# A change to a kernel

A Trainium2 kernel in Tile for eight cores. Each change is traced through the code before it is run; then its result is given, and at the end why.

## The inputs

From the reference program:

~~~python
kernel_name = 'mk_decoder_postln_d1_seqx_r8_10b8e0'
~~~

The reference program's inputs, by name, type and shape, before any split over the cores:

~~~text
x: bfloat16 [16, 128, 256]
ctx_512: bfloat16 [16, 128, 64]
L0_attn_W_in: bfloat16 [9248, 256]
L0_attn_conv_w: bfloat16 [512, 1, 4]
L0_attn_conv_b: bfloat16 [512]
L0_attn_A_log: bfloat16 [32]
L0_attn_D_param: bfloat16 [512]
L0_attn_dt_bias: bfloat16 [32]
L0_attn_W_out: bfloat16 [256, 512]
L0_ffn_gate: bfloat16 [8, 256]
L0_ffn_expert_bias: bfloat16 [8]
L0_ffn_w1: bfloat16 [8, 128, 256]
L0_ffn_w2: bfloat16 [8, 256, 128]
L0_ffn_w3: bfloat16 [8, 128, 256]
L0_ffn_shared_w1: bfloat16 [128, 256]
L0_ffn_shared_w2: bfloat16 [256, 128]
L0_ffn_shared_w3: bfloat16 [128, 256]
~~~

## The kernel

This version passes the check below.

~~~python
import numpy as np
import ml_dtypes
import concourse.bass as bass
import concourse.tile as tile
from concourse import mybir
BF = mybir.dt.bfloat16
F32 = mybir.dt.float32
ACTF = mybir.ActivationFunctionType
ALU = mybir.AluOpType
AX = mybir.AxisListType
ALL8 = ("core_a", "core_b", "hbm")
GROUPS = [list(range(8))]
BIG = -30000.0
def input_shard_spec():
    return {
        "L0_attn_conv_w": (ALL8, None, None),
        "L0_attn_conv_b": (ALL8,),
        "L0_attn_A_log": (ALL8,),
        "L0_attn_D_param": (ALL8,),
        "L0_attn_dt_bias": (ALL8,),
    }
def _bf(a):
    return np.ascontiguousarray(np.asarray(a, dtype=np.float32).astype(ml_dtypes.bfloat16))
def _constants():
    k = np.arange(128)
    ident = np.eye(128)
    decl = np.zeros((128, 128))
    decl[:64, :64] = np.eye(64)
    decl[:64, 64:] = np.eye(64)
    for a in range(2):
        decl[64 + 3 * a : 67 + 3 * a, 64 * a : 64 * a + 64] = 1
    decr = np.zeros((128, 2, 192))
    kk, ll = np.meshgrid(np.arange(64), np.arange(64), indexing="ij")
    m = np.where(ll < kk, BIG, 0.0)
    decr[:64, :, 0:64] = m[:, None, :]
    decr[:64, :, 64:128] = m[:, None, :]
    for p in range(2):
        for s in range(3):
            decr[70 + 2 * s + p, p, 64:192] = -1
            decr[76 + 2 * s + p, p, 0:64] = -1
    g = (k // 8) % 4
    maskq = (g[:, None] == np.arange(4)[None, :]).astype(np.float32)
    nsel = -((k % 32)[:, None] == np.arange(4)[None, :]).astype(np.float32)
    nsel = np.repeat(nsel[:, :, None], 128, axis=2).reshape(128, 512)
    big = np.concatenate([4 * ident, decl, decr.reshape(128, 384), maskq, nsel], axis=1)
    tri = (k[:, None] <= k[None, :]).astype(np.float32)
    tri = np.ascontiguousarray(np.concatenate([tri[:, 64:128], tri], axis=1))
    return _bf(ident), _bf(big), tri
def kernel(tc, ins, outs):
    nc = tc.nc
    out = outs[0]
    x = ins["x"]
    W = ins["L0_attn_W_in"]
    cid, cbig, ctri = _constants()
    d_id = nc.inline_tensor(cid, "c_id")
    d_big = nc.inline_tensor(cbig, "c_big")
    d_tri = nc.inline_tensor(ctri, "c_tri")
    NCB = cbig.shape[1]
    scr = nc.dram_tensor("scr", [3, 64, 192], BF)
    from contextlib import ExitStack
    with ExitStack() as es:
        P = es.enter_context(tc.sbuf_pool(name="persist", bufs=1))
        WK = es.enter_context(tc.sbuf_pool(name="work", bufs=2))
        PPH = es.enter_context(tc.psum_pool(name="pph", bufs=5))
        PSY = es.enter_context(tc.psum_pool(name="psy", bufs=1))
        PTL = es.enter_context(tc.psum_pool(name="ptl", bufs=2))
        def mk(pool, nm):
            def f(dt=F32):
                return pool.tile([128, 512 if dt == F32 else 1024], dt, name=nm, tag=nm)
            return f
        pph, ptl = mk(PPH, "phps"), mk(PTL, "tlps")
        cnt = [0]
        def evac(o, i):
            cnt[0] += 1
            if cnt[0] % 2:
                nc.scalar.copy(o, i)
            else:
                nc.vector.tensor_copy(o, i)
        idt = P.tile([128, 128], BF, name="idt")
        cst = P.tile([128, NCB], BF, name="cst")
        tri = P.tile([128, 192], F32, name="tri")
        xT = [P.tile([128, 2, 1024], BF, name=f"xT{h}") for h in range(2)]
        wB = P.tile([128, 4, 256], BF, name="wB")
        wC = P.tile([128, 4, 256], BF, name="wC")
        wv = P.tile([64, 256], BF, name="wv")
        wg = P.tile([68, 256], BF, name="wg")
        xown = P.tile([128, 2, 256], BF, name="xown")
        ctx = P.tile([128, 2, 64], BF, name="ctx")
        cw = P.tile([128, 4], BF, name="cw")
        dcol = P.tile([128, 1], BF, name="dcol")
        cbL = P.tile([128, 128], BF, name="cbL")
        ones = P.tile([128, 512], BF, name="ones")
        dtb = P.tile([128, 4], BF, name="dtb")
        alog = P.tile([128, 4], BF, name="alog")
        ebias = P.tile([128, 8], BF, name="ebias")
        gn = P.tile([8, 256], BF, name="gn")
        woT = P.tile([128, 4, 256], BF, name="woT")
        w1T = P.tile([128, 2, 1152], BF, name="w1T")
        w3T = P.tile([128, 2, 1152], BF, name="w3T")
        w2T = P.tile([128, 9, 256], BF, name="w2T")
        nc.gpsimd.dma_start(idt[:], d_id[:, :])
        pid = nc.scalar.partition_id()
        xf = x.rearrange("b l d -> (b l) d")
        T = nc.sync.dma_start_transpose
        T(xT[0][:], xf[0:1024, :])
        nc.scalar.dma_start(wg[0:64, :], W[bass.ds(pid * 64 + 512, 64), :])
        nc.scalar.dma_start(wg[64:68, :], W[bass.ds(pid * 4 + 9216, 4), :])
        nc.scalar.dma_start(
            wC[:], W[bass.ds(pid * 512 + 5120, 512), :].rearrange("(h n) d -> n h d", h=4)
        )
        nc.scalar.dma_start(
            wB[:], W[bass.ds(pid * 512 + 1024, 512), :].rearrange("(h n) d -> n h d", h=4)
        )
        nc.scalar.dma_start(wv[:], W[bass.ds(pid * 64, 64), :])
        T(xT[1][:], xf[1024:2048, :])
        T(w1T[:, :, 0:1024], ins["L0_ffn_w1"].rearrange("e h d -> (e h) d"))
        T(w1T[:, :, 1024:1152], ins["L0_ffn_shared_w1"][:, :])
        T(w3T[:, :, 0:1024], ins["L0_ffn_w3"].rearrange("e h d -> (e h) d"))
        T(w3T[:, :, 1024:1152], ins["L0_ffn_shared_w3"][:, :])
        T(w2T[:, 0:8, :].rearrange("h e d -> h (e d)"), ins["L0_ffn_w2"].rearrange("e d h -> (e d) h"))
        T(w2T[:, 8, :], ins["L0_ffn_shared_w2"][:, :])
        T(woT[:], ins["L0_attn_W_out"][:, :])
        def own_loads():
            spid = nc.sync.partition_id()
            for t in range(2):
                nc.sync.dma_start(xown[:, t, :], x[bass.ds(spid + 8 * t, 1), :, :].rearrange("o l d -> (o l) d"))
                nc.sync.dma_start(
                    ctx[:, t, :], ins["ctx_512"][bass.ds(spid + 8 * t, 1), :, :].rearrange("o l d -> (o l) d")
                )
        nc.gpsimd.dma_start(cst[:], d_big[:, :])
        nc.gpsimd.dma_start(dtb[:], ins["L0_attn_dt_bias"][:].unsqueeze(0).to_broadcast([128, 4]))
        nc.gpsimd.dma_start(alog[:], ins["L0_attn_A_log"][:].unsqueeze(0).to_broadcast([128, 4]))
        nc.gpsimd.dma_start(tri[:], d_tri[:, :])
        cwd = ins["L0_attn_conv_w"].rearrange("c o k -> c (o k)")
        dpd = ins["L0_attn_D_param"][:].unsqueeze(1)
        cbd = ins["L0_attn_conv_b"][:].unsqueeze(0)
        nc.vector.memset(cbL[:], 0.0)
        nc.vector.memset(ones[:], 1.0)
        mhalf = P.tile([128, 1], F32, name="mhalf")
        nc.vector.memset(mhalf[:], -0.5)
        nc.gpsimd.dma_start(cw[:], cwd.unsqueeze(0).to_broadcast([2, 64, 4]))
        nc.gpsimd.dma_start(dcol[:], dpd.unsqueeze(0).to_broadcast([2, 64, 1]))
        nc.gpsimd.dma_start(cbL[0:1, :], cbd.unsqueeze(1).to_broadcast([1, 2, 64]))
        nc.scalar.preload_act_table_set("natural_log_exp_and_others")
        idn = idt[:]
        id4 = cst[:, 0:128]
        decl_c = cst[:, 128:256]
        decr_c = cst[:, 256:640].rearrange("k (p l) -> k p l", p=2)
        maskq = cst[:, 640:644]
        nsel = cst[:, 644:1156].rearrange("k (g t) -> k g t", g=4)
        decL = P.tile([128, 16, 2, 64], BF, name="decL")
        decR = P.tile([128, 2, 16, 192], BF, name="decR")
        Mt = [P.tile([128, 2, 256], BF, name=f"Mt{i}") for i in range(4)]
        for m in Mt:
            nc.vector.memset(m[:, :, 0:64], 0.0)
        V1 = [P.tile([128, 8, 2, 32], BF, name=f"V1_{h}") for h in range(2)]
        V2 = [P.tile([128, 8, 2, 32], BF, name=f"V2_{h}") for h in range(2)]
        vT = [P.tile([128, 4, 131], BF, name=f"vT{h}") for h in range(2)]
        for h in range(2):
            nc.vector.memset(V1[h][:], 0.0)
            nc.vector.memset(V2[h][:], 0.0)
            nc.vector.memset(vT[h][:, :, 0:3], 0.0)
        nc.gpsimd.tensor_copy(
            decL[0:82].rearrange("k i a m -> k i (a m)"),
            decl_c[0:82].unsqueeze(1).to_broadcast([82, 16, 128]),
        )
        for p in range(2):
            nc.gpsimd.tensor_copy(
                decR[0:82, p], decr_c[0:82, p].unsqueeze(1).to_broadcast([82, 16, 192])
            )
        nA = P.tile([128, 4], F32, name="nA")
        nc.scalar.activation(nA[:], alog[:], ACTF.Exp)
        nc.vector.tensor_scalar(nA[:], nA[:], -1.0, None, ALU.mult)
        dg = P.tile([128, 4, 128], BF, name="dg")
        DD = P.tile([128, 128], BF, name="DD")
        WT = P.tile([128, 2, 8, 128], BF, name="WT")
        WvT = P.tile([128, 2, 64], BF, name="WvT")
        WgT = P.tile([128, 2, 68], BF, name="WgT")
        def wtrans():
            for c, src in ((1, wC), (0, wB)):
                pt = pph(BF)
                for kt in range(2):
                    for hd in range(4):
                        q = (kt * 4 + hd) * 128
                        nc.tensor.transpose(pt[:, q : q + 128], src[:, hd, kt * 128 : kt * 128 + 128], idn)
                pv = pt[:].rearrange("p (k h n) -> p k h n", k=2, h=4)
                if c:
                    nc.vector.tensor_copy(WT[:, :, 4:8, :], pv)
                else:
                    nc.scalar.copy(WT[:, :, 0:4, :], pv)
            pt = ptl(BF)
            ptv = pt[:, 0:128].rearrange("p (k c) -> p k c", k=2)
            for kt in range(2):
                nc.tensor.transpose(ptv[:, kt, :], wv[:, kt * 128 : kt * 128 + 128], idn[0:64, 0:64])
            nc.vector.tensor_copy(WvT[:], ptv)
        def wgtrans():
            pt = ptl(BF)
            ptv = pt[:, 0:136].rearrange("p (k c) -> p k c", k=2)
            for kt in range(2):
                nc.tensor.transpose(ptv[:, kt, :], wg[:, kt * 128 : kt * 128 + 128], idn[0:68, 0:68])
            nc.vector.tensor_copy(WgT[:], ptv)
        graw = P.tile([128, 16, 64], BF, name="graw")
        dts = P.tile([128, 16, 4], F32, name="dts")
        def gates(g):
            gp = ptl()
            gpv = gp[:].rearrange("p (i c) -> p i c", i=4)
            for i in range(4):
                for kt in range(2):
                    o = (4 * (g % 2) + i) * 128
                    nc.tensor.matmul(
                        gpv[:, i, 0:68], xT[g // 2][:, kt, o : o + 128], WgT[:, kt, :],
                        start=(kt == 0), stop=(kt == 1),
                    )
            nc.vector.tensor_tensor(
                dts[:, 4 * g : 4 * g + 4, :], gpv[:, :, 64:68],
                dtb[:].unsqueeze(1).to_broadcast([128, 4, 4]), ALU.add,
            )
            nc.scalar.copy(graw[:, 4 * g : 4 * g + 4, :], gpv[:, :, 0:64])
        softd = {}
        sp = P.tile([128, 64], F32, name="sp")
        ld = P.tile([128, 2, 16, 2], F32, name="ld")
        S = P.tile([64, 3, 192], BF, name="S")
        r1 = P.tile([64, 192], F32, name="r1")
        def softplus():
            dtf = dts[:].rearrange("p s h -> p (s h)")
            nc.vector.scalar_tensor_tensor(sp[:], dtf, -1.0, dtf, ALU.mult, ALU.min)
            nc.scalar.activation(sp[:], sp[:], ACTF.Exp)
            softd["ln"] = nc.scalar.activation(sp[:], sp[:], ACTF.Ln, bias=1.0)
            nc.vector.scalar_tensor_tensor(sp[:], dtf, 0.0, sp[:], ALU.max, ALU.add)
            nc.vector.tensor_tensor(
                ld[:].rearrange("t p i a -> t i p a"),
                sp[:].rearrange("t (i p a) -> t i p a", p=2, a=2),
                nA[:].rearrange("t (p a) -> t p a", p=2).unsqueeze(1).to_broadcast([128, 16, 2, 2]),
                ALU.mult,
            )
        def cumsum():
            cp = ptl()
            nc.tensor.matmul(
                cp[0:64, 0:192], ld[:].rearrange("t p i a -> t (p i a)"), tri[:], start=True, stop=True
            )
            nc.vector.tensor_copy(S[:, 0, :], cp[0:64, 0:192])
            nc.vector.tensor_tensor(r1[:], cp[0:64, 0:192], S[:, 0, :], ALU.subtract)
            nc.vector.tensor_copy(S[:, 1, :], r1[:])
            nc.vector.tensor_tensor(r1[:], r1[:], S[:, 1, :], ALU.subtract)
            nc.vector.tensor_copy(S[:, 2, :], r1[:])
            nc.gpsimd.dma_start(scr.rearrange("s q l -> q s l"), S[:])
            sL = scr.rearrange("s (p r) l -> (s p) r l", p=2)
            sR = scr.rearrange("s (q a) l -> a s q l", a=2)
            Rv = decR[:].rearrange("k p i l -> k (p i) l")
            Lv = decL[:].rearrange("k i a m -> k (i a) m")
            for a in range(2):
                nc.sync.dma_start(Rv[64 + 3 * a : 67 + 3 * a], sR[a])
            nc.sync.dma_start(Lv[70:76], sL[:, :, 64:128])
            nc.sync.dma_start(Lv[76:82], sL[:, :, 128:192])
        nc.gpsimd.dma_start(gn[:], ins["L0_ffn_gate"][:, :])
        nc.gpsimd.dma_start(ebias[:], ins["L0_ffn_expert_bias"][:].unsqueeze(0).to_broadcast([128, 8]))
        for k in range(4):
            nc.vector.tensor_scalar(dg[:, k, :], idn, cw[:, k : k + 1], None, ALU.mult)
        nc.vector.tensor_scalar(DD[:], idn, dcol[:], None, ALU.mult)
        bcs = {}
        vss = {}
        def bcproj(g):
            h, q = g // 2, g % 2
            for hd in range(4):
                t = P.tile([128, 2, 512], BF, name=f"bc{g}_{hd}")
                for c in range(2):
                    pb = pph()
                    for kt in range(2):
                        nc.tensor.matmul(
                            pb[:], WT[:, kt, c * 4 + hd, :], xT[h][:, kt, q * 512 : q * 512 + 512],
                            start=(kt == 0), stop=(kt == 1),
                        )
                    evac(t[:, c, :], pb[:])
                bcs[g, hd] = t
                yield
        gs = P.tile([128, 16, 64], BF, name="gs")
        gth = P.tile([128, 16, 64], BF, name="gth")
        ysend = [P.tile([128, 8, 64], BF, name=f"ysend{h}") for h in range(2)]
        yrecv = [P.tile([128, 8, 64], BF, name=f"yrecv{h}") for h in range(2)]
        ypsd = {}
        def vconv(h):
            vp = pph()
            for q in range(2):
                for kt in range(2):
                    nc.tensor.matmul(
                        vp[64 * q : 64 * q + 64, :], WvT[:, kt, :],
                        xT[h][:, kt, 512 * q : 512 * q + 512],
                        start=(kt == 0), stop=(kt == 1),
                    )
            yield
            nc.scalar.copy(vT[h][:, :, 3:131], vp[:].rearrange("p (i t) -> p i t", i=4))
            cv = pph()
            nc.tensor.matmul(cv[:], cbL[:], ones[:], start=True, stop=False)
            for k in range(4):
                nc.tensor.matmul(
                    cv[:], dg[:, k, :], vT[h][:, :, k : k + 128], start=False, stop=(k == 3)
                )
            yield
            vth = WK.tile([128, 512], BF, name="vth")
            vs = vss[h] = P.tile([128, 4, 128], BF, name=f"vs{h}")
            with tc.issue_after(softd["ln"].ins):
                nc.scalar.activation(vth[:], cv[:], ACTF.Tanh, scale=0.5)
            nc.vector.scalar_tensor_tensor(
                vs[:].rearrange("p i t -> p (i t)"), vth[:], 1.0, cv[:], ALU.add, ALU.mult
            )
            yield
            vtp = pph(BF)
            for i in range(4):
                nc.tensor.transpose(vtp[:, i * 128 : i * 128 + 128], vs[:, i, :], idn)
            vv = vtp[:, 0:512].rearrange("p (i q r a c) -> p a q i r c", i=4, q=2, r=2, a=2)
            for q in range(2):
                sl = slice(4 * q, 4 * q + 4)
                nc.scalar.copy(V1[h][0:64, sl, :, 0:16], vv[0:64, 0, q])
                nc.vector.tensor_copy(V1[h][64:128, sl, :, 16:32], vv[0:64, 1, q])
                nc.scalar.copy(V2[h][0:64, sl, :, 0:16], vv[64:128, 0, q])
                nc.vector.tensor_copy(V2[h][64:128, sl, :, 16:32], vv[64:128, 1, q])
        mi = [0]
        def slots(h):
            vs = vss[h]
            hs = slice(8 * h, 8 * h + 8)
            with tc.issue_after(softd["ln"].ins):
                nc.scalar.activation(gth[:, hs], graw[:, hs], ACTF.Tanh, scale=0.5)
            nc.vector.scalar_tensor_tensor(gs[:, hs], gth[:, hs], 1.0, graw[:, hs], ALU.add, ALU.mult)
            yps = PSY.tile([128, 512], F32, name="yps", tag="yps")
            yq = yps[:].rearrange("p (q i c) -> p q i c", q=2, i=4)
            yv = yps[:].rearrange("p (s c) -> p s c", s=8)
            for i in range(4):
                nc.tensor.matmul(
                    yq[:, :, i, :], vs[:, i, :], DD[:], start=(i == 0), stop=False,
                    skip_group_check=True,
                )
            def ymm(sl, M):
                for p in range(2):
                    last = sl == 7 and p == 1
                    nc.tensor.matmul(
                        yv[:, sl, 32 * p : 32 * p + 32], M[:, p, 128:256], V1[h][:, sl, p, :],
                        start=False, stop=False, skip_group_check=True,
                    )
                    nc.tensor.matmul(
                        yv[:, sl, 32 * p : 32 * p + 32], M[:, p, 0:128], V2[h][:, sl, p, :],
                        start=False, stop=last, skip_group_check=True,
                    )
            prev = []
            for n in range(4):
                cur = []
                decs = []
                for sl in (2 * n, 2 * n + 1):
                    slot = 8 * h + sl
                    dp = pph()
                    nc.tensor.matmul(
                        dp[:, 0:384], decL[0:82, slot].rearrange("k a m -> k (a m)"),
                        decR[0:82, :, slot, :], start=True, stop=True,
                    )
                    dec = WK.tile([128, 2, 192], BF, name="dec", bufs=4)
                    nc.scalar.activation(
                        dec[:], dp[:, 0:384].rearrange("p (r l) -> p r l", r=2), ACTF.Exp
                    )
                    decs.append(dec)
                for sl in (2 * n, 2 * n + 1):
                    slot = 8 * h + sl
                    g = slot // 4
                    o = 128 * (slot % 4)
                    cb = pph()
                    for p in range(2):
                        for a in range(2):
                            b = bcs[g, 2 * p + a]
                            ps = slice(64 * a, 64 * a + 64)
                            nc.tensor.matmul(
                                cb[ps, p * 192 : p * 192 + 64], b[:, 0, o + 64 : o + 128],
                                b[:, 1, o + 64 : o + 128], start=True, stop=True,
                            )
                            nc.tensor.matmul(
                                cb[ps, p * 192 + 64 : p * 192 + 192], b[:, 0, o : o + 64],
                                b[:, 1, o : o + 128], start=True, stop=True,
                            )
                    M = Mt[mi[0] % 4]
                    mi[0] += 1
                    nc.vector.tensor_tensor(
                        M[:, :, 64:256], cb[:, 0:384].rearrange("p (r l) -> p r l", r=2),
                        decs[sl - 2 * n][:], ALU.mult,
                    )
                    cur.append((sl, M))
                yield
                for a in prev:
                    ymm(*a)
                prev = cur
                yield
            for a in prev:
                ymm(*a)
            nc.vector.tensor_tensor(ysend[h][:], yv, gs[:, 8 * h : 8 * h + 8, :], ALU.mult)
        def a2a(h):
            with tc.collective(replica_groups=GROUPS, shared_outs=[yrecv[h][:]], sems=1) as cc:
                (rs,) = cc.sems
                inc = cc.remote_dma_broadcast_einops(
                    yrecv[h][:], ysend[h][:], remote_sem=rs, rearrange="R p S c -> S p R c"
                )
                cc.wait_inc(rs, inc, acquire=[yrecv[h][:]])
        mrep = [P.tile([128, 2, 4, 32], BF, name=f"mrep{t}") for t in range(2)]
        for t in range(2):
            nc.gpsimd.memset(mrep[t][:], 0.0)
        def layernorm(src, dst, eps):
            st = WK.tile([128, 6], F32, name="st")
            mv = WK.tile([128, 2], F32, name="mv")
            nc.vector.bn_stats(st[:], src)
            nc.vector.bn_aggr(mv[:], st[:])
            nc.vector.tensor_scalar(mv[:, 1:2], mv[:, 1:2], eps, None, ALU.add)
            nc.gpsimd.tensor_tensor(mv[:, 1:2], mv[:, 1:2], mhalf[:], ALU.pow)
            nc.vector.tensor_scalar(dst, src, mv[:, 0:1], mv[:, 1:2], ALU.subtract, ALU.mult)
        ebh = P.tile([128, 8], F32, name="ebh")
        nc.vector.tensor_scalar(ebh[:], ebias[:], 0.5, None, ALU.add)
        osend = [P.tile([128, 256], BF, name=f"osend{h}") for h in range(2)]
        oall = [P.tile([128, 8, 256], BF, name=f"oall{h}") for h in range(2)]
        def tail(t, ps):
            yT = WK.tile([128, 4, 128], BF, name="yT")
            yr = yrecv[t][:].rearrange("p s c -> p (s c)")
            ap_ = ps()
            nc.tensor.matmul(ap_[:, 0:256], id4, xown[:, t, :], start=True, stop=False)
            pt = ps(BF)
            for c in range(4):
                nc.tensor.transpose(pt[:, c * 128 : c * 128 + 128], yr[:, c * 128 : c * 128 + 128], idn)
            nc.scalar.copy(yT[:], pt[:, 0:512].rearrange("p (c t) -> p c t", c=4))
            yield
            for c in range(4):
                nc.tensor.matmul(ap_[:, 0:256], yT[:, c, :], woT[:, c, :], start=False, stop=(c == 3))
            yield
            x1 = WK.tile([128, 256], BF, name="x1")
            layernorm(ap_[:, 0:256], x1[:], 16e-5)
            yield
            pt = ps(BF)
            for i in range(2):
                nc.tensor.transpose(pt[:, i * 128 : i * 128 + 128], x1[:, i * 128 : i * 128 + 128], idn)
            qT = WK.tile([128, 2, 128], BF, name="qT")
            nc.scalar.copy(qT[:], pt[:, 0:256].rearrange("p (i t) -> p i t", i=2))
            yield
            ex = WK.tile([128, 32, 128], BF, name="ex")
            mT = WK.tile([128, 2, 128], BF, name="mT")
            def fwd(i, j):
                pb = ps()
                r = slice(32 * j, 32 * j + 32)
                nc.tensor.matmul(
                    pb[:], qT[r, i, :], kblk[r, t, i].rearrange("p g t -> p (g t)"),
                    start=True, stop=True,
                )
                nc.vector.tensor_reduce(
                    mrep[t][:, i, j, 0:4], pb[:].rearrange("p (h t) -> p h t", h=4), AX.X, ALU.max
                )
            def mtr(i):
                pt = ps(BF)
                nc.tensor.transpose(pt[:, 0:128], mrep[t][:, i].rearrange("p j h -> p (j h)"), idn)
                nc.vector.tensor_copy(mT[:, i], pt[:, 0:128])
            def bwd(i, js):
                pbs = [ps() for _ in js]
                for g in range(4):
                    for j, pb in zip(js, pbs):
                        r = slice(32 * j, 32 * j + 32)
                        nc.tensor.matmul(
                            pb[:, g * 128 : g * 128 + 128], kblk[r, t, i, g], qT[r, i, :],
                            start=(g == 0), stop=False, skip_group_check=True,
                        )
                for g in range(4):
                    for j, pb in zip(js, pbs):
                        r = slice(32 * j, 32 * j + 32)
                        nc.tensor.matmul(
                            pb[:, g * 128 : g * 128 + 128], nsel[r, g], mT[r, i],
                            start=False, stop=(g == 3), skip_group_check=True,
                        )
                for j, pb in zip(js, pbs):
                    k0 = 4 * (4 * i + j)
                    nc.scalar.activation(
                        ex[:, k0 : k0 + 4, :], pb[:].rearrange("p (h t) -> p h t", h=4), ACTF.Exp,
                        scale=float(8 ** -0.5),
                    )
            for j in range(4):
                fwd(0, j)
                if j % 2:
                    yield
            mtr(0)
            yield
            for jj in range(2):
                bwd(0, (2 * jj, 2 * jj + 1))
                yield
                fwd(1, 2 * jj)
                fwd(1, 2 * jj + 1)
                yield
            mtr(1)
            yield
            for jj in range(2):
                bwd(1, (2 * jj, 2 * jj + 1))
                yield
            av = ps()
            avv = av[:, 0:288].rearrange("p (h d) -> p h d", h=32)
            for hh_ in range(32):
                nc.tensor.matmul(
                    avv[:, hh_, :], ex[:, hh_, :], vaug[:, t, hh_ // 4, :], start=True, stop=True
                )
            yield
            rc = WK.tile([128, 32], F32, name="rc")
            nc.vector.reciprocal(rc[:].unsqueeze(2), avv[:, :, 8:9])
            xp = WK.tile([128, 256], F32, name="xp")
            nc.vector.tensor_tensor(
                xp[:].rearrange("p (h d) -> p h d", h=32), avv[:, :, 0:8],
                rc[:].unsqueeze(2).to_broadcast([128, 32, 8]), ALU.mult,
            )
            nc.vector.tensor_tensor(xp[:], xp[:], x1[:], ALU.add)
            x2 = WK.tile([128, 256], BF, name="x2")
            layernorm(xp[:], x2[:], 1e-5)
            yield
            pt = ps(BF)
            for i in range(2):
                nc.tensor.transpose(pt[:, i * 128 : i * 128 + 128], x2[:, i * 128 : i * 128 + 128], idn)
            x2T = WK.tile([128, 2, 128], BF, name="x2T")
            nc.scalar.copy(x2T[:], pt[:, 0:256].rearrange("p (i t) -> p i t", i=2))
            yield
            gp = ps()
            for kt in range(2):
                nc.tensor.matmul(gp[:, 0:8], x2T[:, kt, :], gT[:, kt, :], start=(kt == 0), stop=(kt == 1))
            sg = WK.tile([128, 8], F32, name="sg")
            sb = WK.tile([128, 8], F32, name="sb")
            m8 = WK.tile([128, 8], F32, name="m8")
            s1 = WK.tile([128, 8], F32, name="s1")
            s2 = WK.tile([128, 8], F32, name="s2")
            nc.scalar.activation(sg[:], gp[:, 0:8], ACTF.Tanh, scale=0.5)
            nc.vector.scalar_tensor_tensor(sb[:], sg[:], 0.5, ebh[:], ALU.mult, ALU.add)
            nc.vector.max(m8[:], sb[:])
            nc.vector.tensor_scalar(s2[:], sb[:], m8[:, 1:2], 0.25, ALU.is_ge, ALU.mult)
            nc.vector.scalar_tensor_tensor(s1[:], sg[:], 1.0, s2[:], ALU.add, ALU.mult)
            nc.vector.scalar_tensor_tensor(s2[:], s1[:], 2.0, s1[:], ALU.mult, ALU.mult)
            yield
            hh = WK.tile([128, 9, 128], BF, name="hh")
            hT = WK.tile([128, 9, 128], BF, name="hT")
            for e0, ne in ((8, 1), (0, 4), (4, 4)):
                n = ne * 128
                pa, pb = ps(), ps()
                for dst, wT in ((pa, w1T), (pb, w3T)):
                    for kt in range(2):
                        nc.tensor.matmul(
                            dst[:, 0:n], x2T[:, kt, :], wT[:, kt, e0 * 128 : e0 * 128 + n],
                            start=(kt == 0), stop=(kt == 1),
                        )
                yield
                th = WK.tile([128, 512], BF, name="th")
                for e in range(ne):
                    nc.scalar.activation(
                        th[:, e * 128 : e * 128 + 128], pa[:, e * 128 : e * 128 + 128], ACTF.Tanh,
                        scale=s1[:, e0 + e : e0 + e + 1] if e0 < 8 else 0.5,
                    )
                g1 = WK.tile([128, 512], F32, name="g1")
                nc.vector.scalar_tensor_tensor(g1[:, 0:n], th[:, 0:n], 1.0, pa[:, 0:n], ALU.add, ALU.mult)
                for e in range(ne):
                    cs = slice(e * 128, e * 128 + 128)
                    nc.vector.scalar_tensor_tensor(
                        hh[:, e0 + e, :], g1[:, cs], s2[:, e0 + e : e0 + e + 1] if e0 < 8 else 0.5,
                        pb[:, cs], ALU.mult, ALU.mult,
                    )
                yield
                pt = ps(BF)
                for e in range(ne):
                    nc.tensor.transpose(pt[:, e * 128 : e * 128 + 128], hh[:, e0 + e, :], idn)
                evac(hT[:, e0 : e0 + ne, :], pt[:, 0:n].rearrange("p (e n) -> p e n", e=ne))
            yield
            op_ = ps()
            nc.tensor.matmul(op_[:, 0:256], idn, x2[:], start=True, stop=False)
            order = [8, 0, 1, 2, 3, 4, 5, 6, 7]
            for e in order:
                nc.tensor.matmul(
                    op_[:, 0:256], hT[:, e, :], w2T[:, e, :], start=False, stop=(e == 7),
                )
            yield
            layernorm(op_[:, 0:256], osend[t][:], 1e-5)
            with tc.collective(replica_groups=GROUPS, shared_outs=[oall[t][:]], sems=1) as cc:
                (rs,) = cc.sems
                inc = cc.remote_dma_broadcast_einops(
                    oall[t][:], osend[t][:], remote_sem=rs, repeat="R p c -> S p R c"
                )
                cc.wait_inc(rs, inc, acquire=[oall[t][:]])
            nc.sync.dma_start(out.rearrange("(t r) l d -> t l r d", t=2)[t], oall[t][:])
        gT = P.tile([128, 2, 8], BF, name="gT")
        krep = P.tile([128, 2, 2, 128], BF, name="krep")
        kblk = P.tile([128, 2, 2, 4, 128], BF, name="kblk")
        vaug = P.tile([128, 2, 8, 9], BF, name="vaug")
        crep = P.tile([128, 2, 8, 4, 8], BF, name="crep")
        def prep():
            yield
            pt = ptl(BF)
            for kt in range(2):
                nc.tensor.transpose(pt[:, kt * 8 : kt * 8 + 8], gn[:, kt * 128 : kt * 128 + 128], idn[0:8, 0:8])
            nc.vector.tensor_copy(gT[:], pt[:, 0:16].rearrange("p (k e) -> p k e", k=2))
            nc.gpsimd.memset(vaug[:], 1.0)
            for t in range(2):
                c8 = ctx[:, t, :].rearrange("p (k d) -> p k d", k=8)
                nc.gpsimd.tensor_copy(vaug[:, t, :, 0:8], c8)
                for gg in range(4):
                    nc.gpsimd.tensor_copy(crep[:, t, :, gg, :], c8)
                yield
                pt = ptl(BF)
                for i in range(2):
                    nc.tensor.transpose(
                        pt[:, i * 128 : i * 128 + 128],
                        crep[:, t, 4 * i : 4 * i + 4].rearrange("p k g d -> p (k g d)"), idn,
                    )
                nc.scalar.copy(krep[:, t], pt[:, 0:256].rearrange("p (i t) -> p i t", i=2))
                for i in range(2):
                    nc.gpsimd.tensor_tensor(
                        kblk[:, t, i], krep[:, t, i].unsqueeze(1).to_broadcast([128, 4, 128]),
                        maskq.unsqueeze(2).to_broadcast([128, 4, 128]), ALU.mult,
                    )
        alt = [0]
        def late(dt=F32):
            alt[0] += 1
            return (ptl if alt[0] % 7 < 2 else pph)(dt)
        def run(g, n=10**9):
            for _ in range(n):
                if next(g, 0) == 0:
                    return False
            return True
        def chain(*gs_):
            for g in gs_:
                for _ in g:
                    yield 1
        def merge(main, side, na, nb, delay=0):
            main, side = chain(main), chain(side)
            run(main, delay)
            while run(main, na):
                run(side, nb)
            return side
        with tc.manual_schedule(engines={mybir.EngineType.PE}):
            wm = ptl()
            for _ in range(10):
                nc.tensor.matmul(wm[:], ones[:, 0:128], ones[:], start=True, stop=True)
            wgtrans()
            gates(0)
            gates(1)
            wtrans()
            m = chain(bcproj(0), bcproj(1))
            v = chain(vconv(0))
            run(m, 1)
            gates(2)
            gates(3)
            softplus()
            run(m, 1)
            run(v, 1)
            run(m, 1)
            run(v, 1)
            run(m, 1)
            cumsum()
            own_loads()
            while run(m, 1):
                run(v, 1)
            run(v)
            sl0 = merge(slots(0), prep(), 1, 1)
            for h in range(2):
                nc.vector.tensor_copy(yrecv[h][:, 0, 0:1], w1T[:, 0, 1151:1152])
                nc.vector.tensor_copy(yrecv[h][:, 0, 0:2], w3T[:, 0, 1150:1152])
                nc.vector.tensor_copy(yrecv[h][:, 0, 0:2], w2T[:, 8, 0:2])
                nc.vector.tensor_copy(yrecv[h][:, 0, 0:2], woT[:, 0, 0:2])
                nc.vector.tensor_copy(yrecv[h][:, 0, 0:2], Mt[3][:, 0, 254:256])
            run(sl0)
            a2a(0)
            t0 = chain(tail(0, ptl))
            m = chain(bcproj(2), bcproj(3), vconv(1))
            run(m, 3)
            while run(m, 1):
                run(t0, 1)
            m = chain(slots(1))
            while run(m, 2):
                run(t0, 1)
            a2a(1)
            run(t0, 4)
            t1 = chain(tail(1, late))
            while run(t1, 1):
                run(t0, 1)
            run(t0)
~~~

## The check

Each version is built for the chip and then run in the instruction-level simulator with its race detector on. The run must end, and the outputs must be finite and agree with the reference within bounds. A version can fail by a data race, a semaphore race, a deadlock, NaN or inf, wrong values, a read of memory that it has not written, or a refusal by the build. The simulator fills memory that was never written with NaN and refuses most reads of bytes that still belong to an earlier tile. Tile gives a tile its slot at its first write; tiles of one tag take their slots in the order in which the code first writes them, while other ready work may be reordered; a deadlock over slots is found when the kernel is built.

## Change 1, to the kernel above

~~~diff
--- before.py
+++ after.py
@@ -70,9 +70,11 @@
             return f
         pph, ptl = mk(PPH, "phps"), mk(PTL, "tlps")
         cnt = [0]
+        mode = ["alt"]
         def evac(o, i):
             cnt[0] += 1
-            if cnt[0] % 2:
+            act = {"alt": cnt[0] % 2 == 1, "act": True, "dve": False, "act2": cnt[0] % 3 != 0}[mode[0]]
+            if act:
                 nc.scalar.copy(o, i)
             else:
                 nc.vector.tensor_copy(o, i)
@@ -103,14 +105,14 @@
         xf = x.rearrange("b l d -> (b l) d")
         T = nc.sync.dma_start_transpose
         T(xT[0][:], xf[0:1024, :])
-        nc.scalar.dma_start(wg[0:64, :], W[bass.ds(pid * 64 + 512, 64), :])
-        nc.scalar.dma_start(wg[64:68, :], W[bass.ds(pid * 4 + 9216, 4), :])
         nc.scalar.dma_start(
             wC[:], W[bass.ds(pid * 512 + 5120, 512), :].rearrange("(h n) d -> n h d", h=4)
         )
         nc.scalar.dma_start(
             wB[:], W[bass.ds(pid * 512 + 1024, 512), :].rearrange("(h n) d -> n h d", h=4)
         )
+        nc.scalar.dma_start(wg[0:64, :], W[bass.ds(pid * 64 + 512, 64), :])
+        nc.scalar.dma_start(wg[64:68, :], W[bass.ds(pid * 4 + 9216, 4), :])
         nc.scalar.dma_start(wv[:], W[bass.ds(pid * 64, 64), :])
         T(xT[1][:], xf[1024:2048, :])
         T(w1T[:, :, 0:1024], ins["L0_ffn_w1"].rearrange("e h d -> (e h) d"))
@@ -226,6 +228,7 @@
             nc.vector.scalar_tensor_tensor(sp[:], dtf, -1.0, dtf, ALU.mult, ALU.min)
             nc.scalar.activation(sp[:], sp[:], ACTF.Exp)
             softd["ln"] = nc.scalar.activation(sp[:], sp[:], ACTF.Ln, bias=1.0)
+            yield 1
             nc.vector.scalar_tensor_tensor(sp[:], dtf, 0.0, sp[:], ALU.max, ALU.add)
             nc.vector.tensor_tensor(
                 ld[:].rearrange("t p i a -> t i p a"),
@@ -233,6 +236,7 @@
                 nA[:].rearrange("t (p a) -> t p a", p=2).unsqueeze(1).to_broadcast([128, 16, 2, 2]),
                 ALU.mult,
             )
+            yield 1
         def cumsum():
             cp = ptl()
             nc.tensor.matmul(
@@ -254,9 +258,10 @@
             nc.sync.dma_start(Lv[76:82], sL[:, :, 128:192])
         nc.gpsimd.dma_start(gn[:], ins["L0_ffn_gate"][:, :])
         nc.gpsimd.dma_start(ebias[:], ins["L0_ffn_expert_bias"][:].unsqueeze(0).to_broadcast([128, 8]))
-        for k in range(4):
-            nc.vector.tensor_scalar(dg[:, k, :], idn, cw[:, k : k + 1], None, ALU.mult)
-        nc.vector.tensor_scalar(DD[:], idn, dcol[:], None, ALU.mult)
+        def diags():
+            for k in range(4):
+                nc.vector.tensor_scalar(dg[:, k, :], idn, cw[:, k : k + 1], None, ALU.mult)
+            nc.vector.tensor_scalar(DD[:], idn, dcol[:], None, ALU.mult)
         bcs = {}
         vss = {}
         def bcproj(g):
@@ -272,7 +277,7 @@
                         )
                     evac(t[:, c, :], pb[:])
                 bcs[g, hd] = t
-                yield
+                yield 1
         gs = P.tile([128, 16, 64], BF, name="gs")
         gth = P.tile([128, 16, 64], BF, name="gth")
         ysend = [P.tile([128, 8, 64], BF, name=f"ysend{h}") for h in range(2)]
@@ -287,7 +292,7 @@
                         xT[h][:, kt, 512 * q : 512 * q + 512],
                         start=(kt == 0), stop=(kt == 1),
                     )
-            yield
+            yield 1
             nc.scalar.copy(vT[h][:, :, 3:131], vp[:].rearrange("p (i t) -> p i t", i=4))
             cv = pph()
             nc.tensor.matmul(cv[:], cbL[:], ones[:], start=True, stop=False)
@@ -295,15 +300,14 @@
                 nc.tensor.matmul(
                     cv[:], dg[:, k, :], vT[h][:, :, k : k + 128], start=False, stop=(k == 3)
                 )
-            yield
+            yield 1
             vth = WK.tile([128, 512], BF, name="vth")
             vs = vss[h] = P.tile([128, 4, 128], BF, name=f"vs{h}")
-            with tc.issue_after(softd["ln"].ins):
-                nc.scalar.activation(vth[:], cv[:], ACTF.Tanh, scale=0.5)
+            nc.scalar.activation(vth[:], cv[:], ACTF.Tanh, scale=0.5)
             nc.vector.scalar_tensor_tensor(
                 vs[:].rearrange("p i t -> p (i t)"), vth[:], 1.0, cv[:], ALU.add, ALU.mult
             )
-            yield
+            yield 1
             vtp = pph(BF)
             for i in range(4):
                 nc.tensor.transpose(vtp[:, i * 128 : i * 128 + 128], vs[:, i, :], idn)
@@ -317,10 +321,6 @@
         mi = [0]
         def slots(h):
             vs = vss[h]
-            hs = slice(8 * h, 8 * h + 8)
-            with tc.issue_after(softd["ln"].ins):
-                nc.scalar.activation(gth[:, hs], graw[:, hs], ACTF.Tanh, scale=0.5)
-            nc.vector.scalar_tensor_tensor(gs[:, hs], gth[:, hs], 1.0, graw[:, hs], ALU.add, ALU.mult)
             yps = PSY.tile([128, 512], F32, name="yps", tag="yps")
             yq = yps[:].rearrange("p (q i c) -> p q i c", q=2, i=4)
             yv = yps[:].rearrange("p (s c) -> p s c", s=8)
@@ -380,11 +380,16 @@
                         decs[sl - 2 * n][:], ALU.mult,
                     )
                     cur.append((sl, M))
-                yield
                 for a in prev:
                     ymm(*a)
                 prev = cur
-                yield
+                if n == 1:
+                    hs = slice(8 * h, 8 * h + 8)
+                    nc.scalar.activation(gth[:, hs], graw[:, hs], ACTF.Tanh, scale=0.5)
+                    nc.vector.scalar_tensor_tensor(
+                        gs[:, hs], gth[:, hs], 1.0, graw[:, hs], ALU.add, ALU.mult
+                    )
+                yield 1
             for a in prev:
                 ymm(*a)
             nc.vector.tensor_tensor(ysend[h][:], yv, gs[:, 8 * h : 8 * h + 8, :], ALU.mult)
@@ -419,19 +424,18 @@
             for c in range(4):
                 nc.tensor.transpose(pt[:, c * 128 : c * 128 + 128], yr[:, c * 128 : c * 128 + 128], idn)
             nc.scalar.copy(yT[:], pt[:, 0:512].rearrange("p (c t) -> p c t", c=4))
-            yield
+            yield 1
             for c in range(4):
                 nc.tensor.matmul(ap_[:, 0:256], yT[:, c, :], woT[:, c, :], start=False, stop=(c == 3))
-            yield
             x1 = WK.tile([128, 256], BF, name="x1")
             layernorm(ap_[:, 0:256], x1[:], 16e-5)
-            yield
+            yield 2
             pt = ps(BF)
             for i in range(2):
                 nc.tensor.transpose(pt[:, i * 128 : i * 128 + 128], x1[:, i * 128 : i * 128 + 128], idn)
             qT = WK.tile([128, 2, 128], BF, name="qT")
             nc.scalar.copy(qT[:], pt[:, 0:256].rearrange("p (i t) -> p i t", i=2))
-            yield
+            yield 1
             ex = WK.tile([128, 32, 128], BF, name="ex")
             mT = WK.tile([128, 2, 128], BF, name="mT")
             def fwd(i, j):
@@ -473,27 +477,28 @@
             for j in range(4):
                 fwd(0, j)
                 if j % 2:
-                    yield
+                    yield 1 + j // 2
             mtr(0)
-            yield
+            yield 1
             for jj in range(2):
                 bwd(0, (2 * jj, 2 * jj + 1))
-                yield
+                yield 1
                 fwd(1, 2 * jj)
                 fwd(1, 2 * jj + 1)
-                yield
+                yield 1
+            yield 1
             mtr(1)
-            yield
+            yield 1
             for jj in range(2):
                 bwd(1, (2 * jj, 2 * jj + 1))
-                yield
+                yield 1
             av = ps()
             avv = av[:, 0:288].rearrange("p (h d) -> p h d", h=32)
             for hh_ in range(32):
                 nc.tensor.matmul(
                     avv[:, hh_, :], ex[:, hh_, :], vaug[:, t, hh_ // 4, :], start=True, stop=True
                 )
-            yield
+            yield 1
             rc = WK.tile([128, 32], F32, name="rc")
             nc.vector.reciprocal(rc[:].unsqueeze(2), avv[:, :, 8:9])
             xp = WK.tile([128, 256], F32, name="xp")
@@ -504,13 +509,13 @@
             nc.vector.tensor_tensor(xp[:], xp[:], x1[:], ALU.add)
             x2 = WK.tile([128, 256], BF, name="x2")
             layernorm(xp[:], x2[:], 1e-5)
-            yield
+            yield 3
             pt = ps(BF)
             for i in range(2):
                 nc.tensor.transpose(pt[:, i * 128 : i * 128 + 128], x2[:, i * 128 : i * 128 + 128], idn)
             x2T = WK.tile([128, 2, 128], BF, name="x2T")
             nc.scalar.copy(x2T[:], pt[:, 0:256].rearrange("p (i t) -> p i t", i=2))
-            yield
+            yield 1
             gp = ps()
             for kt in range(2):
                 nc.tensor.matmul(gp[:, 0:8], x2T[:, kt, :], gT[:, kt, :], start=(kt == 0), stop=(kt == 1))
@@ -525,7 +530,7 @@
             nc.vector.tensor_scalar(s2[:], sb[:], m8[:, 1:2], 0.25, ALU.is_ge, ALU.mult)
             nc.vector.scalar_tensor_tensor(s1[:], sg[:], 1.0, s2[:], ALU.add, ALU.mult)
             nc.vector.scalar_tensor_tensor(s2[:], s1[:], 2.0, s1[:], ALU.mult, ALU.mult)
-            yield
+            yield 1
             hh = WK.tile([128, 9, 128], BF, name="hh")
             hT = WK.tile([128, 9, 128], BF, name="hT")
             for e0, ne in ((8, 1), (0, 4), (4, 4)):
@@ -537,7 +542,7 @@
                             dst[:, 0:n], x2T[:, kt, :], wT[:, kt, e0 * 128 : e0 * 128 + n],
                             start=(kt == 0), stop=(kt == 1),
                         )
-                yield
+                yield 1
                 th = WK.tile([128, 512], BF, name="th")
                 for e in range(ne):
                     nc.scalar.activation(
@@ -552,12 +557,12 @@
                         hh[:, e0 + e, :], g1[:, cs], s2[:, e0 + e : e0 + e + 1] if e0 < 8 else 0.5,
                         pb[:, cs], ALU.mult, ALU.mult,
                     )
-                yield
+                yield 1
                 pt = ps(BF)
                 for e in range(ne):
                     nc.tensor.transpose(pt[:, e * 128 : e * 128 + 128], hh[:, e0 + e, :], idn)
                 evac(hT[:, e0 : e0 + ne, :], pt[:, 0:n].rearrange("p (e n) -> p e n", e=ne))
-            yield
+            yield 1
             op_ = ps()
             nc.tensor.matmul(op_[:, 0:256], idn, x2[:], start=True, stop=False)
             order = [8, 0, 1, 2, 3, 4, 5, 6, 7]
@@ -565,7 +570,7 @@
                 nc.tensor.matmul(
                     op_[:, 0:256], hT[:, e, :], w2T[:, e, :], start=False, stop=(e == 7),
                 )
-            yield
+            yield 1
             layernorm(op_[:, 0:256], osend[t][:], 1e-5)
             with tc.collective(replica_groups=GROUPS, shared_outs=[oall[t][:]], sems=1) as cc:
                 (rs,) = cc.sems
@@ -580,7 +585,7 @@
         vaug = P.tile([128, 2, 8, 9], BF, name="vaug")
         crep = P.tile([128, 2, 8, 4, 8], BF, name="crep")
         def prep():
-            yield
+            yield 1
             pt = ptl(BF)
             for kt in range(2):
                 nc.tensor.transpose(pt[:, kt * 8 : kt * 8 + 8], gn[:, kt * 128 : kt * 128 + 128], idn[0:8, 0:8])
@@ -591,7 +596,7 @@
                 nc.gpsimd.tensor_copy(vaug[:, t, :, 0:8], c8)
                 for gg in range(4):
                     nc.gpsimd.tensor_copy(crep[:, t, :, gg, :], c8)
-                yield
+                yield 1
                 pt = ptl(BF)
                 for i in range(2):
                     nc.tensor.transpose(
@@ -607,7 +612,7 @@
         alt = [0]
         def late(dt=F32):
             alt[0] += 1
-            return (ptl if alt[0] % 7 < 2 else pph)(dt)
+            return pph(dt)
         def run(g, n=10**9):
             for _ in range(n):
                 if next(g, 0) == 0:
@@ -615,57 +620,67 @@
             return True
         def chain(*gs_):
             for g in gs_:
-                for _ in g:
-                    yield 1
-        def merge(main, side, na, nb, delay=0):
-            main, side = chain(main), chain(side)
-            run(main, delay)
-            while run(main, na):
-                run(side, nb)
-            return side
-        with tc.manual_schedule(engines={mybir.EngineType.PE}):
+                yield from g
+        def weave(main, side):
+            main = chain(main)
+            for w in side:
+                for _ in range(w):
+                    if not run(main, 1):
+                        return
+            run(main)
+        with tc.manual_schedule(
+            engines={mybir.EngineType.PE, mybir.EngineType.Activation, mybir.EngineType.DVE}
+        ):
             wm = ptl()
-            for _ in range(10):
+            for _ in range(9):
                 nc.tensor.matmul(wm[:], ones[:, 0:128], ones[:], start=True, stop=True)
+            wtrans()
             wgtrans()
             gates(0)
             gates(1)
-            wtrans()
+            diags()
             m = chain(bcproj(0), bcproj(1))
             v = chain(vconv(0))
-            run(m, 1)
+            s_ = softplus()
+            run(m, 2)
             gates(2)
             gates(3)
-            softplus()
+            run(s_, 1)
             run(m, 1)
-            run(v, 1)
-            run(m, 1)
-            run(v, 1)
+            run(s_, 1)
+            mode[0] = "act"
             run(m, 1)
             cumsum()
             own_loads()
+            run(m, 1)
+            mode[0] = "alt"
+            run(v, 1)
             while run(m, 1):
                 run(v, 1)
             run(v)
-            sl0 = merge(slots(0), prep(), 1, 1)
+        with tc.manual_schedule(engines={mybir.EngineType.PE}):
+            s0 = slots(0)
+            p = prep()
+            run(s0, 1)
+            run(p, 1)
+            run(s0, 1)
+            run(p)
             for h in range(2):
+                nc.vector.tensor_copy(yrecv[h][:, 0, 0:2], Mt[3][:, 0, 254:256])
                 nc.vector.tensor_copy(yrecv[h][:, 0, 0:1], w1T[:, 0, 1151:1152])
                 nc.vector.tensor_copy(yrecv[h][:, 0, 0:2], w3T[:, 0, 1150:1152])
                 nc.vector.tensor_copy(yrecv[h][:, 0, 0:2], w2T[:, 8, 0:2])
                 nc.vector.tensor_copy(yrecv[h][:, 0, 0:2], woT[:, 0, 0:2])
-                nc.vector.tensor_copy(yrecv[h][:, 0, 0:2], Mt[3][:, 0, 254:256])
-            run(sl0)
+            run(s0)
             a2a(0)
             t0 = chain(tail(0, ptl))
-            m = chain(bcproj(2), bcproj(3), vconv(1))
+            m = chain(bcproj(2), bcproj(3), vconv(1), slots(1))
+            mode[0] = "act2"
             run(m, 3)
-            while run(m, 1):
-                run(t0, 1)
-            m = chain(slots(1))
-            while run(m, 2):
-                run(t0, 1)
+            weave(m, t0)
+            mode[0] = "alt"
             a2a(1)
-            run(t0, 4)
+            run(t0, 2)
             t1 = chain(tail(1, late))
             while run(t1, 1):
                 run(t0, 1)
~~~

### Trace

1. The hunks in order.
- `evac`: `mode` picks ScalarE or VectorE per copy.
- `wg` DMAs move behind `wC`, `wB`.
- `softplus` becomes a generator, two yields.
- `dg`/`DD` writes move into `diags()`.
- `bcproj`, `vconv`, `tail`, `prep`: `yield` gets weights; one yield in `tail` is removed, one added.
- `vconv`: `issue_after` is dropped.
- `slots`: `gth`/`gs` move to `n == 1`; one yield per `n`.
- `late` always returns `pph` (tag `phps`, 5 slots).
- `chain` uses `yield from`; `weave` replaces `merge`.
- The first manual block orders PE, ACT and DVE; a second orders PE; the driver is reordered, and `slots(1)` joins `m`.

2. `run` and `chain`. `next(g, 0) == 0` needs nonzero yields: the weights are 1, 2, 3, and `1 + j // 2` is 1 at j=1 and 2 at j=3. `run(g, n)` passes n yields whatever their weights. A spent generator returns False.

3. Writers before readers in block 1. `wtrans` writes `WT`, `WvT`, then `wgtrans` writes `WgT`, read by `gates(0)`. `diags()` precedes `vconv`'s read of `dg` and `slots`' read of `DD`. `gates(0..3)` fill `dts` before `run(s_, 1)`. The second `run(s_, 1)` writes `ld` and stops at the last yield; `cumsum()` follows. `m` has 8 yields: 2+1+1+1 = 5 run early. The loop does hd 1, 2, 3 of g=1 with `vconv` segments 2, 3, 4. With ACT and DVE fixed in program order every dependency still points backwards in the trace. Without `issue_after` `vconv(0)`'s Tanh still follows the Ln, since `softplus` is traced first and block 1 fixes ACT in program order.

4. PSUM in block 1. `vp` is written in segment 1 and read in segment 2; one `bcproj` head (2 tiles, each evacuated at once) lies between. `cv` behaves alike. At most 1 held + 2 new of 5 slots. `ptl` tiles (`wm`, `pt`, `gp`, `cp`) have their readers traced straight after.

5. `slots(0)` and the `Mt` read. `run(s0, 1)` is n=0 (`Mt[0]`, `Mt[1]`), the second is n=1 (`Mt[2]`, `Mt[3]`). `M[:, :, 64:256]` covers `Mt[3][:, 0, 254:256]` before the copy into `yrecv`. n=2 rewrites `Mt[0]`, `Mt[1]` after n=1's `ymm` of slots 0, 1; n=3 rewrites `Mt[2]`, `Mt[3]` after n=2's `ymm`. `gs[:, hs]` is written at n=1, before the `ysend` multiply. `run(p)` finishes `prep`, so `kblk`, `vaug`, `gT` exist before `tail(0)`.

6. `weave(m, t0)`. `m` has 4+4+3+4 = 15 yields; `run(m, 3)` leaves 12. The yields of `tail`, labelled: Y1(1) after `yT`, Y2(2) after the first layernorm, Y3(1) `qT`, Y4(1), Y5(2) `fwd`, Y6(1) `mtr(0)`, Y7..Y10 (1 each), Y11 extra, Y12 `mtr(1)`, Y13, Y14 `bwd(1)`, Y15 `av`, Y16 second layernorm, Y17 `x2T`, Y18 gate, Y19..Y24 experts, Y25, Y26 `op_`. Cumulative weights: 1, 3, 4, 5, 7, 8, 9, 10, 11, 12 at Y10. At Y11 the 13th `run(main, 1)` executes the last `ymm` and the `ysend[1]` write, returns False, and `weave` returns with `t0` at Y11. `vconv(1)` ends at step 9 of 12, in the same `next` that starts `slots(1)`, so `vss[1]`, `V1[1]`, `V2[1]` and `bcs[2..3]` are written first. Does `return` from the `for` close `t0`? The caller still holds it, so it resumes later.

7. Slots during the weave. `tail(0)` uses `ptl` only, 2 slots, and nothing in `m` uses `ptl`. Its demand: `ap_` + `pt` = 2; `bwd` takes 2 after earlier tiles have been read; `pa`, `pb` = 2, both read before `pt`; `av` is read in the Y16 segment before the next `pt`. `m` alone uses `pph`: per n, 2 `dp` and 2 `cb`, each read inside the segment. `yps` (1 slot) was released by the `ysend[0]` multiply. No cycle forms.

8. `tail(1)` on `pph`. `ap_` + `pt` = 2, `fwd` 1 each, `bwd` 2, `pa`/`pb` + `pt` at most 3 of 5. `t0` stays on `ptl`, so the tails share no PSUM tag. The two row-tile matmuls in `bwd` go to separate tiles, hence separate banks.

9. `WK` tags (bufs=2) with both tails live. `run(t0, 2)` takes `t0` to Y13. Loop trip k takes `t1` to Yk and `t0` to Y(13+k); trip 13 reaches Y26, trip 14 ends `t0`. Tags with one tile per tail (`yT`, `x1`, `qT`, `ex`, `mT`, `x2`, `hh`, `hT`, `sg`…) number two in all and fit. `th`, `g1`: `t0` uses them on trips 7, 9, 11, `t1` on 20, 22, 24, each read within its segment. `st`, `mv` are written and read inside one `layernorm`; order t1 (trip 2), t0 (trip 3), t0 (trip 14), t1 (16, 27). Every slot's readers are traced before the tile that reuses it.

10. Collectives and remote writes. Order stays a2a(0), a2a(1), all-gather 0, all-gather 1 on all cores. The ten small copies into `yrecv[h]` still precede `a2a(0)`, so the transposed weights `w1T`, `w3T`, `w2T`, `woT` have landed before remote writes begin; the reordering among them changes nothing, as all five write overlapping bytes on VectorE under Tile's tracking. `xT[1]` is read by `gates(2)`, upstream of `ysend[0]`. `t0` segments up to Y11 wait on `yrecv[0]` in PE order, which depends on each core's `slots(0)` and on the small copies into `yrecv[0]`, all traced earlier; `a2a(1)` depends on `slots(1)`, whose PE work waits at most on a2a(0). No cross-core cycle.

11. Engines and banks. `evac` on either engine reads PSUM and writes bf16 SBUF, legal for both; each PSUM tile has a single copy. Where ACT and DVE both read one bank (`gp`, `vtp`, `cv`, `pa`), Tile serialises same-bank pairs. The Trainium skill, "PSUM — Partial Sum Buffer", warns that a second `first_mm` in the same bank and quadrant clears an open group's bits: `ap_` and `yps` stay open across yields but each owns its bank. The Trainium skill, "ScalarE activation tables: per-element evaluation and per-set limits", has the back end place table loads, so the moved Tanh affects time only. SBUF and PSUM allocations are unchanged (5+1+2 banks).

12. Weighing. No read precedes its writer, no slot cycle was found, and arithmetic is unchanged. How `manual_schedule` treats two blocks and three engines is not in the printed lines; the verdict does not rest on it. The riskiest moved access is the copy from `Mt[3][:, 0, 254:256]`, closed by the second `run(s0, 1)`, whose n=1 multiply writes `M[:, :, 64:256]` of `Mt[3]`. The remaining risk is a slot or ordering deadlock at build. The version is expected to pass.

Verdict before the run: it passes the check (chance of passing: 82 in 100).

### Result

The version passed the check.

## Why change 1 passed

A near version deadlocked:

~~~text
concourse.bass_interp.DeadlockException: Deadlock detected!
Tile tlps_1018 (needed by I-1020, InstMatmult from kernel.py::460) is waiting for a slot of tag 'tlps' (without tag= or offset=, a tile's tag is its name) of pool 'ptl' (bufs=2); all of that tag's slots are held by tlps_1009, tlps_1017.
If the tiles on a line above must be live at the same time, raise bufs= for their tag or give some of them another tag.
Core 0, ins I-1021, InstMatmult from kernel.py::460 deadlocked waiting for instruction I-1020, InstMatmult from kernel.py::460 to start in instruction I-1021
[cut]
~~~

From that version to this one:

~~~diff
--- before.py
+++ after.py
@@ -613,5 +613,5 @@
         def late(dt=F32):
             alt[0] += 1
-            return (ptl if alt[0] % 7 < 2 else pph)(dt)
+            return pph(dt)
         def run(g, n=10**9):
             for _ in range(n):
~~~

The weakest place is the `tlps` tag (`bufs=2`) once both tails run. `weave` leaves `t0` just before `mtr(1)`, and `run(t0, 2)` stops it at Y13, just before `bwd(1, (2, 3))`. That segment takes `pbs = [ps() for _ in js]` and interleaves matmuls into both tiles, so it needs both slots.

`return pph(dt)` keeps `tail(1)` off that tag. In the near version the first `late` call has `alt[0] % 7 < 2` (1 % 7 = 1), so `ap_` of `tail(1)` takes a `tlps` slot, freed only by the `layernorm` after the `woT` matmuls. Line 460 is the first `nc.tensor.matmul` of `bwd`, so `tlps_1017` and `tlps_1018` are the two `pbs`; `tlps_1009` is that `ap_`, the only other `tlps` tile still waiting for later accesses at that point. I-1020 has no slot, and I-1021 waits behind it. The remaining matmuls into `tlps_1017` and the `woT` matmuls stand later in the manual PE order, so neither holder is released.

The rule comes from the message and the code: live tiles of a tag cannot exceed `bufs` when their release lies behind the waiting instruction.

The original kernel has the same `late` line. There `t0` had passed 8 + 4 + 4 = 16 yields, beyond `bwd`, and needed one slot at a time (`pt`, then `gp`) while `ap_` was live. Behaviour on a chip: not run.

The trace in hindsight. Step 8 decided it: "`t0` stays on `ptl`, so the tails share no PSUM tag", with step 7's count that `bwd` takes both slots. The yield counts of steps 6 and 9 hold on recount: 15 yields, 12 left, `t0` at Y11, then Y13.

Step 4 is false in one item: "(`wm`, `pt`, `gp`, `cp`) have their readers traced straight after". `wm` has nine matmul writers and no reader.

Step 12 ranked the `Mt[3]` copy riskiest; the near run points to the `tlps` slots at Y14 instead. The result settles the doubts of step 12: two `manual_schedule` blocks build, and no slot deadlock forms.

To carry over. When a change shifts how far one generator has advanced before another starts under a fixed PE order, list for each shared PSUM tag the tiles held across a yield plus those the interleaved segment needs at once, and compare the sum with `bufs`.
